# A change to a kernel

A Trainium2 kernel in raw Bass. Each change is traced through the code before it is run; then its result is given, and at the end why.

## The inputs

From the reference program:

~~~python
kernel_name = 'mk_seq_preln_d1_jaxref_r8_93c2b7'
_drawn_inputs = setup_inputs
def setup_inputs(seed: int=0):
    np.random.seed(seed)
    _w = jnp.asarray
    def _L0_attn_setup():
        import jax, jax.numpy as jnp
        import numpy as np
        B, T, D = (2, 256, 128)
        H, DH = (16, 64)
        BASE = 10000.0
        def _rotate_half(u):
            u1, u2 = (u[..., :u.shape[-1] // 2], u[..., u.shape[-1] // 2:])
            return jnp.concatenate((-u2, u1), axis=-1)
        def _rope_cos_sin(seq_len, dim, dtype):
            inv_freq = 1.0 / BASE ** (jnp.arange(0, dim, 2, dtype=jnp.float32) / dim)
            t = jnp.arange(seq_len, dtype=jnp.float32)
            freqs = jnp.einsum('i,j->ij', t, inv_freq)
            emb = jnp.concatenate((freqs, freqs), axis=-1)
            return (emb.astype(dtype), jnp.cos(emb).astype(dtype), jnp.sin(emb).astype(dtype))
        key = jax.random.key(seed)
        k1, k2, k3 = jax.random.split(key, 3)
        x = jax.random.normal(k1, (B, T, D), dtype=jnp.float32)
        qkv_w = jax.random.normal(k2, (3 * H * DH, D), dtype=jnp.float32) * np.sqrt(2.0 / (3 * H * DH))
        out_w = jax.random.normal(k3, (D, H * DH), dtype=jnp.float32) * np.sqrt(2.0 / D)
        return {'x': x, 'qkv_w': qkv_w, 'out_w': out_w}
    _L0_attn_in = _L0_attn_setup()
    def _L0_ffn_setup():
        import jax, jax.numpy as jnp
        import numpy as np
        CAPACITY_FACTOR = 1.25
        key = jax.random.key(seed)
        ks = jax.random.split(key, 6)
        B, S, H, E = (4, 512, 128, 8)
        scale = 1.0 / np.sqrt(H)
        return {'tokens': jax.random.normal(ks[0], (B, S, H), dtype=jnp.float32), 'gate_w': jax.random.normal(ks[1], (E, H), dtype=jnp.float32) * scale, 'w1': jax.random.normal(ks[2], (E, H, H), dtype=jnp.float32) * scale, 'b1': jax.random.normal(ks[3], (E, H), dtype=jnp.float32) * 0.01, 'w2': jax.random.normal(ks[4], (E, H, H), dtype=jnp.float32) * scale, 'b2': jax.random.normal(ks[5], (E, H), dtype=jnp.float32) * 0.01}
    _L0_ffn_in = _L0_ffn_setup()
    _d = {'L0_attn_x': _L0_attn_in['x'], 'L0_attn_qkv_w': _L0_attn_in['qkv_w'], 'L0_attn_out_w': _L0_attn_in['out_w'], 'L0_ffn_gate_w': _L0_ffn_in['gate_w'], 'L0_ffn_w1': _L0_ffn_in['w1'], 'L0_ffn_b1': _L0_ffn_in['b1'], 'L0_ffn_w2': _L0_ffn_in['w2'], 'L0_ffn_b2': _L0_ffn_in['b2']}
    _x0 = _d['L0_attn_x']
    _d['L0_attn_x'] = jax.random.normal(jax.random.fold_in(jax.random.key(seed), 1), (2, 1024, 128), dtype=_x0.dtype)
    del _x0
    return _d
def setup_inputs(seed=0):
    import zlib
    import numpy as np
    out = dict(_drawn_inputs(seed))
    spreads = {}
    factors = {}
    for name, (base, spread) in spreads.items():
        noise = np.random.default_rng([zlib.crc32(name.encode()), seed]).standard_normal(out[name].shape)
        drawn = base * np.exp(spread * noise) if base else spread * noise
        out[name] = jnp.asarray(drawn.astype(out[name].dtype))
    for name, factor in factors.items():
        out[name] = (out[name] * factor).astype(out[name].dtype)
    return out
~~~

## The kernel

This version passes the check below.

~~~python
from contextlib import ExitStack
import concourse.bass as bass
from concourse import mybir
F32 = mybir.dt.float32
F32R = mybir.dt.float32r
BF16 = mybir.dt.bfloat16
I32 = mybir.dt.int32
ALU = mybir.AluOpType
ACT = mybir.ActivationFunctionType
AX = mybir.AxisListType
P = 128
MASKED = -3.0e38
EPS = 1e-5
UNITS = [(0, 0), (0, 1), (1, 0), (1, 1)]
KT = [4, 8, 4, 8]
T_OF = [0, 4, 12, 16]
T_STEP = 24
LAG = 3
S_STEP = 16
SPREADS = 24
X_STEP = 4
J_STEP = 8
def step_order():
    events = [(u, ki) for u in range(4) for ki in range(KT[u])]
    extra = {
        (0, 0): [("J", 0)], (0, 1): [("J", 1)], (0, 2): [("J", 2)], (0, 3): [("Y", 1, 3), ("J", 3)],
        (1, 0): [("J", 4)], (1, 1): [("J", 5)], (1, 2): [("J", 6)], (1, 3): [("J", 7)],
        (1, 4): [("Y", 0, 0)], (1, 5): [("X", 0)], (1, 6): [("X", 1)],
        (2, 1): [("X", 2)], (2, 2): [("X", 3)], (2, 3): [("Y", 0, 1)],
        (3, 3): [("Y", 0, 2)],
    }
    order = []
    for n, (u, ki) in enumerate(events):
        order.append(("T", u, ki))
        order.append(("PV", 1 if n < LAG else 0, *events[n - LAG]))
        ahead = 1 if u == 3 else 0
        if UNITS[u][1] == 1:
            if ki < 4:
                order.append(("S", ahead, (u + 1) % 4, ki))
            if ki == 7:
                order.append(("S", ahead, (u + 2) % 4, 0))
        elif ki < 3:
            order.append(("S", 0, u + 1, ki + 1))
        order += extra.get((u, ki), [])
    return order
def exp_later(order):
    out = []
    held = [("S", 0, 1, 0)]
    for item in order:
        if item[0] == "S" and item[3] < 3:
            held.append(item)
            continue
        out.append(item)
        if item[0] == "T":
            out += held
            held = []
    return out
ORDER = step_order()
ACT_ORDER = exp_later(ORDER)
RING = 3
SHARED = [i for i in ORDER if i[0] in ("T", "J", "X", "Y")]
BANK = {item: n % RING for n, item in enumerate(SHARED)}
def bank_before(item, first, last):
    n, back = SHARED.index(item), 0
    while True:
        n -= 1
        if n < 0:
            if first:
                return None
            n, back = len(SHARED) - 1, 1
        was = SHARED[n]
        absent = (first and was[0] == "Y" and was[1] == 1) or (last and not back and was[0] in ("J", "X"))
        if BANK[was] == BANK[item] and not absent:
            return was, back
def attention_moe_kernel(nc, x, qkv_wT, out_wT, gate_wT, w1T, b1T, w2T, b2, cos, sin, ident_in, mask_in, lower_in, out):
    N, D = x.shape
    TILES = N // P
    B = 2
    QT = TILES // B
    E = gate_wT.shape[1]
    CAP = int(1.25 * N / E)
    PAIRS = qkv_wT.shape[1] // 384
    HEADS = 2 * PAIRS
    STEPS = 2 * PAIRS
    x_v = x.rearrange("(t p) d -> p t d", p=P)
    out_v = out.rearrange("(t p) d -> p t d", p=P)
    with ExitStack() as ctx:
        def sb(name, shape, dt=F32):
            return ctx.enter_context(nc.sbuf_tensor(name, shape, dt))
        def ps(name, shape, dt=F32):
            return ctx.enter_context(nc.psum_tensor(name, shape, dt))
        def sem(name):
            return ctx.enter_context(nc.semaphore(name))
        y = sb("y", [P, TILES, D])
        w_qkv = sb("w_qkv", [P, PAIRS * 384])
        w_out = sb("w_out", [P, HEADS, D])
        w_gate = sb("w_gate", [P, E])
        cos_s = sb("cos_s", [P, QT, 64])
        sin_s = sb("sin_s", [P, QT, 64])
        ident = sb("ident", [P, P])
        mask_f = sb("mask_f", [P, P])
        mask = sb("mask", [P, P], BF16)
        ident_b = sb("ident_b", [P, P], BF16)
        lower = sb("lower", [P, E, E])
        ones = sb("ones", [P, P])
        stats = sb("stats", [P, TILES, 6])
        mean_var = sb("mean_var", [P, TILES, 2])
        ve = sb("ve", [P, TILES])
        sd = sb("sd", [P, TILES])
        r0 = sb("r0", [P, TILES])
        r1 = sb("r1", [P, TILES])
        rstd = sb("rstd", [P, TILES])
        xnT = sb("xnT", [P, N])
        qkv = sb("qkv", [P, QT, 384])
        roped = sb("roped", [P, QT, 256])
        rope_sin = sb("rope_sin", [P, 4, 256])
        qk_pair = sb("qk_pair", [P, 2, 2, 512], F32R)
        q_st = sb("q_st", [P, 2, 2, 1024], F32R)
        k_hi = sb("k_hi", [P, 2, 2, 1024], F32R)
        k_lo = sb("k_lo", [P, 2, 2, 1024], F32R)
        v_st = sb("v_st", [P, 2, QT, 2, P], F32R)
        p0 = sb("p0", [P, 1280])
        p1 = sb("p1", [P, 3328])
        pt_hi0 = sb("pt_hi0", [P, 1408], F32R)
        pt_lo0 = sb("pt_lo0", [P, 1408], F32R)
        pt_hi1 = sb("pt_hi1", [P, 3456], F32R)
        pt_lo1 = sb("pt_lo1", [P, 3456], F32R)
        neg_max = sb("neg_max", [P, S_STEP])
        row_sum = sb("row_sum", [P, 4, 4])
        inv_sum = sb("inv_sum", [P, 4, 4])
        o_t = sb("o_t", [P, 2, 512])
        xn = roped[:, :, :].rearrange("p t (a d) -> p (t a) d", a=2)
        s_ps = ps("s_ps", [P, 2, 1024])
        o_ps = ps("o_ps", [P, 512])
        ring_ps = ps("ring_ps", [P, RING, 512])
        m_ps = ring_ps[:, 0, :]
        load_x = sem("load_x")
        load_c = sem("load_c")
        load_w = sem("load_w")
        load_o = sem("load_o")
        const_ready = sem("const_ready")
        ln_step = sem("ln_step")
        sd_ready = sem("sd_ready")
        xn_ready = sem("xn_ready")
        xn_turned = sem("xn_turned")
        xnT_ready = sem("xnT_ready")
        proj_done = sem("proj_done")
        qkv_ready = sem("qkv_ready")
        rope_part = sem("rope_part")
        rope_ready = sem("rope_ready")
        turned = sem("turned")
        qk_hi_ready = sem("qk_hi_ready")
        qk_ready = sem("qk_ready")
        spread = sem("spread")
        v_hi_ready = sem("v_hi_ready")
        v_ready = sem("v_ready")
        scores_ready = sem("scores_ready")
        max_ready = sem("max_ready")
        probs_ready = sem("probs_ready")
        pt_ready = sem("pt_ready")
        pt_hi_ready = sem("pt_hi_ready")
        pt_split = sem("pt_split")
        pv_done = sem("pv_done")
        o_ready = sem("o_ready")
        y_done = sem("y_done")
        inv_ready = sem("inv_ready")
        y_added = sem("y_added")
        gate_done = sem("gate_done")
        gate_step = sem("gate_step")
        gate_exp = sem("gate_exp")
        gate_shift = sem("gate_shift")
        count_part = sem("count_part")
        count_done = sem("count_done")
        flag_ready = sem("flag_ready")
        stored = sem("stored")
        fw_load = sem("fw_load")
        f_h = sem("f_h")
        f_z = sem("f_z")
        f_e = sem("f_e")
        f_act = sem("f_act")
        f_step = sem("f_step")
        f_y = sem("f_y")
        f_we = sem("f_we")
        f_add = sem("f_add")
        f_end = sem("f_end")
        lg = p0[:, 0:128].rearrange("p (t e) -> p t e", e=E)
        ex = p0[:, 128:256].rearrange("p (t e) -> p t e", e=E)
        pr = p0[:, 256:384].rearrange("p (t e) -> p t e", e=E)
        sel = p0[:, 384:512].rearrange("p (t e) -> p t e", e=E)
        wt = p0[:, 512:640].rearrange("p (t e) -> p t e", e=E)
        g_max = p0[:, 640:656]
        g_sum = p0[:, 656:672]
        g_inv = p0[:, 672:688]
        cnt = p0[:, 688:696]
        keep = p0[:, 696:704]
        any_kept = p0[:, 704:705]
        we = p0[:, 720:736]
        b1c = p0[:, 740:741]
        b2r = p0[0:1, 768:896]
        gt = p1[:, 0:1024].rearrange("p (t e j) -> p t e j", e=E, j=E)
        eq = p1[:, 1024:2048].rearrange("p (t e j) -> p t e j", e=E, j=E)
        z_s = p1[:, 2048:2560]
        e_s = p1[:, 2560:3072]
        w1_s = qkv[:, 0, 0:128]
        w2_s = qkv[:, 0, 128:256]
        hs = o_t[:, 0, :]
        flag = sb("flag", [P, 1], I32)
        def p_off(c, j):
            return sum((4 * c + i + 1) * P for i in range(j))
        def pt_cols(c, ki):
            start = 0
            for k in range(ki + 1):
                first = max(0, k - 4 * c)
                pad = 1 if first == 3 else 0
                width = (4 - first + pad) * P
                if k == ki:
                    return start, width, (first - pad) * P, pad * P
                start += width
        probs = [p0, p1]
        pt_hi = [pt_hi0, pt_hi1]
        pt_lo = [pt_lo0, pt_lo1]
        block = ctx.enter_context(nc.Block())
        def bank(item):
            return ring_ps[:, BANK[item], :]
        def s_cols(u, j):
            wide = UNITS[u][1] == 1
            return s_ps[:, j % 2, :] if wide else s_ps[:, j % 2, 512 * (j // 2):512 * (j // 2) + 512]
        def at(per_step, p, b, i):
            return p * (2 * per_step) + (b * per_step + i)
        def run(eng, step):
            for b in range(B):
                step(0, b, b == 0, False)
            with eng.Fori(1, PAIRS - 1) as p:
                for b in range(B):
                    step(p, b, False, False)
            for b in range(B):
                step(PAIRS - 1, b, False, b == 1)
        def skipped(item, first, last):
            back = item[0] in ("PV", "Y") and item[1] == 1
            ahead = item[0] in ("J", "X") or (item[0] == "S" and item[1] == 1)
            return (first and back) or (last and ahead)
        @block.sync
        def _(sp):
            sp.dma_start(y[:, 0:QT, :], x_v[:, 0:QT, :]).then_inc(load_x, 16)
            sp.dma_start(y[:, QT:TILES, :], x_v[:, QT:TILES, :]).then_inc(load_x, 16)
            sp.dma_start(ident[:, :], ident_in).then_inc(load_c, 16)
            sp.dma_start(w_qkv[:, :], qkv_wT).then_inc(load_w, 16)
            sp.dma_start(cos_s[:, :, :], cos).then_inc(load_c, 16)
            sp.dma_start(sin_s[:, :, :], sin).then_inc(load_c, 16)
            sp.dma_start(mask_f[:, :], mask_in).then_inc(load_c, 16)
            sp.dma_start(lower[:, :, :], lower_in).then_inc(load_c, 16)
            sp.dma_start(w_out[0:64, :, :], out_wT).then_inc(load_o, 16)
            sp.dma_start(w_out[64:128, :, :], out_wT).then_inc(load_o, 16)
            sp.dma_start(w_gate[:, :], gate_wT).then_inc(load_o, 16)
            def spread_step(p, b):
                for hf in range(2):
                    cols = slice(512 * hf, 512 * hf + 512)
                    for k in range(2):
                        sp.wait_ge(qk_ready, at(X_STEP, p, b, 2 * hf + k + 1))
                        for h in range(2):
                            for part in range(2):
                                src = qk_pair[64 * h:64 * h + 64, k, part, :].bitcast(F32)
                                if k:
                                    dst = (k_lo if part else k_hi)[:, b, h, cols].bitcast(F32)
                                    sp.dma_start(dst[0:64, :], src).then_inc(spread, 16)
                                    sp.dma_start(dst[64:128, :], src).then_inc(spread, 16)
                                else:
                                    dst = q_st[64 * part:64 * part + 64, b, h, cols].bitcast(F32)
                                    sp.dma_start(dst, src).then_inc(spread, 16)
            for b in range(B):
                spread_step(0, b)
            with sp.Fori(1, PAIRS) as p:
                for b in range(B):
                    spread_step(p, b)
            sp.wait_ge(y_added, 4 * STEPS)
            sp.dma_start(out_v, y[:, :, :]).then_inc(stored, 16)
            sp.wait_ge(stored, 16)
            sp.wait_ge(flag_ready, 1)
            kept = sp.value_load(flag[0:1, 0:1], min_val=0, max_val=1)
            with sp.If(kept):
                def load_expert(e):
                    sp.dma_start(w1_s, w1T[bass.ds(e, 1)].rearrange("a h f -> (a h) f")).then_inc(fw_load, 16)
                    sp.dma_start(w2_s, w2T[bass.ds(e, 1)].rearrange("a f g -> (a f) g")).then_inc(fw_load, 16)
                    sp.dma_start(b1c, b1T[bass.ds(e, 1)].rearrange("a f o -> (a f) o")).then_inc(fw_load, 16)
                    sp.dma_start(b2r, b2[bass.ds(e, 1)]).then_inc(fw_load, 16)
                load_expert(0)
                with sp.Fori(1, E) as e:
                    sp.wait_ge(f_add, e * 4)
                    load_expert(e)
                sp.wait_ge(f_add, 4 * E)
                sp.dma_start(out_v, y[:, :, :]).then_inc(stored, 16)
                sp.wait_ge(stored, 32)
            sp.nop()
        @block.gpsimd
        def _(pool):
            def rope(p, b, first):
                for hf in range(2):
                    t0 = 4 * hf
                    src = qkv[:, t0:t0 + 4, 0:256].rearrange("p t (s d) -> p t s d", d=64)
                    dst = roped[:, t0:t0 + 4, :].rearrange("p t (s d) -> p t s d", d=64)
                    by_sin = rope_sin[:, :, :].rearrange("p t (s d) -> p t s d", d=64)
                    def table(tab, lo, n):
                        return tab[:, t0:t0 + 4, lo:lo + n].unsqueeze(2).to_broadcast([P, 4, 4, n])
                    pool.wait_ge(qkv_ready, at(J_STEP, p, b, 4 * hf + 4))
                    if first:
                        pool.wait_ge(load_c, 16 * 5)
                        pool.wait_ge(xn_turned, 4)
                    else:
                        pool.wait_ge(turned, at(X_STEP, p, b - 1, 2 * hf + 2))
                    pool.tensor_tensor(dst, src, table(cos_s, 0, 64), ALU.mult).then_inc(rope_part, 1)
                    if hf or not first:
                        pool.wait_ge(rope_ready, at(2, p, b, hf))
                    pool.tensor_tensor(by_sin[:, :, :, 0:32], src[:, :, :, 32:64], table(sin_s, 0, 32),
                                       ALU.mult).then_inc(rope_part, 1)
                    pool.tensor_tensor(by_sin[:, :, :, 32:64], src[:, :, :, 0:32], table(sin_s, 32, 32),
                                       ALU.mult).then_inc(rope_part, 1)
                    pool.wait_ge(rope_part, at(6, p, b, 3 * hf + 3))
                    pool.tensor_tensor(dst, dst, by_sin, ALU.add).then_inc(rope_ready, 1)
            def values(p, b, reused):
                v = qkv[:, :, 256:384].rearrange("p t (h d) -> p t h d", d=64)
                if reused:
                    pool.wait_ge(pv_done, at(4, p, b - 2, 4))
                dst = v_st[:, b, :, :, :]
                pool.tensor_tensor(dst[:, :, :, 0:64], v, ones[:, 0:1].unsqueeze(2).unsqueeze(3).to_broadcast(
                    [P, QT, 2, 64]), ALU.mult).then_inc(v_hi_ready, 1)
                pool.wait_ge(v_hi_ready, at(1, p, b, 1))
                pool.tensor_tensor(dst[:, :, :, 64:128], v, dst[:, :, :, 0:64], ALU.subtract).then_inc(v_ready, 1)
            pool.wait_ge(const_ready, 7)
            for b in range(B):
                rope(0, b, b == 0)
                values(0, b, False)
            with pool.Fori(1, PAIRS) as p:
                for b in range(B):
                    rope(p, b, False)
                    values(p, b, True)
        @block.scalar
        def _(act):
            def deviation(n):
                act.wait_ge(ln_step, n)
                nc.scalar.activation(sd[:, :], ve[:, :], ACT.Sqrt).then_inc(sd_ready, 1)
            def xn_copy(n0):
                for g in range(4):
                    act.wait_ge(xn_turned, n0 + g + 1)
                    nc.scalar.activation(xnT[:, 512 * g:512 * g + 512], ring_ps[:, g % 2, :],
                                         ACT.Copy).then_inc(xnT_ready, 1)
            def project(p, b, t, first):
                if t == 0 and not first:
                    act.wait_ge(rope_ready, at(2, p, b, 0))
                    act.wait_ge(v_ready, at(1, p, b, 0))
                act.wait_ge(proj_done, at(J_STEP, p, b, t + 1))
                nc.scalar.activation(qkv[:, t, :], bank(("J", t))[:, 0:384], ACT.Copy).then_inc(qkv_ready, 1)
            def high(p, b, xi, first):
                hf, k = xi // 2, xi % 2
                if not (first and hf == 0):
                    act.wait_ge(spread, 16 * at(SPREADS, p, b, hf * SPREADS // 2))
                act.wait_ge(turned, at(X_STEP, p, b, xi + 1))
                nc.scalar.activation(qk_pair[:, k, 0, :], bank(("X", xi)), ACT.Copy,
                                     scale=1.0 if k else 0.125).then_inc(qk_hi_ready, 1)
            def exps(p, b, u, j, early):
                c = UNITS[u][1]
                w = (4 * c + j + 1) * P
                if j == 0 and not early:
                    act.wait_ge(pt_ready, at(T_STEP, p, b, [-8, 0, 4, 12][u]))
                act.wait_ge(max_ready, at(S_STEP, p, b, 4 * u + j + 1))
                o = p_off(c, j)
                nc.scalar.activation(probs[c][:, o:o + w], s_cols(u, j)[:, 0:w], ACT.Exp,
                                     bias=neg_max[:, 4 * u + j:4 * u + j + 1],
                                     accum_out=row_sum[:, u, j:j + 1]).then_inc(probs_ready, 1)
            def step(p, b, first, last):
                start = first or (isinstance(p, int) and p == 0)
                pend = []
                for item in ACT_ORDER:
                    if skipped(item, first, last):
                        continue
                    if item[0] == "T":
                        _, u, ki = item
                        c = UNITS[u][1]
                        if ki == 0 and not (first and u < 2):
                            act.wait_ge(pv_done, at(4, p, b, u - 1))
                        act.wait_ge(pt_ready, at(T_STEP, p, b, T_OF[u] + ki + 1))
                        o, w, _, pad = pt_cols(c, ki)
                        nc.scalar.activation(pt_hi[c][:, o + pad:o + w], bank(item)[:, 0:w - pad],
                                             ACT.Copy).then_inc(pt_hi_ready, 1)
                    elif item[0] == "PV":
                        _, d, u, ki = item
                        if ki == KT[u] - 1:
                            if not (first and d == 0 and u < 2):
                                act.wait_ge(y_done, at(4, p, b - d, u - 1))
                            act.wait_ge(pv_done, at(4, p, b - d, u + 1))
                            nc.scalar.activation(o_t[:, u % 2, :], o_ps[:, :], ACT.Copy).then_inc(o_ready, 1)
                    elif item[0] == "S":
                        _, d, u, j = item
                        exps(p, b + d, u, j, first and d == 0 and u < 2)
                    elif item[0] == "J":
                        project(p, b + 1, item[1], False)
                    elif item[0] == "X":
                        high(p, b + 1, item[1], False)
            deviation(1)
            xn_copy(0)
            for t in range(QT):
                project(0, 0, t, True)
            for xi in range(X_STEP):
                high(0, 0, xi, True)
            for j in range(4):
                exps(0, 0, 0, j, True)
            run(act, step)
            act.wait_ge(y_done, 4 * STEPS - 2)
            act.wait_ge(pv_done, 4 * STEPS)
            nc.scalar.activation(o_t[:, 1, :], o_ps[:, :], ACT.Copy).then_inc(o_ready, 1)
            deviation(2)
            xn_copy(4)
            act.wait_ge(gate_shift, 1)
            nc.scalar.activation(ex, lg, ACT.Exp).then_inc(gate_exp, 1)
            act.wait_ge(flag_ready, 1)
            kept = act.value_load(flag[0:1, 0:1], min_val=0, max_val=1)
            with act.If(kept):
                with act.Fori(0, E) as e:
                    act.wait_ge(fw_load, e * 64 + 64)
                    for g in range(4):
                        act.wait_ge(f_h, e * 4 + (g + 1))
                        nc.scalar.activation(z_s, o_ps[:, :], ACT.Identity, bias=b1c).then_inc(f_z, 1)
                        act.wait_ge(f_z, e * 4 + (g + 1))
                        nc.scalar.activation(e_s, z_s, ACT.Exp, scale=-1.0).then_inc(f_e, 1)
            act.nop()
        @block.vector
        def _(dve):
            def layernorm(k):
                for t in range(TILES):
                    nc.vector.bn_stats(stats[:, t, :], y[:, t, :]).then_inc(gate_step, 1)
                dve.wait_ge(gate_step, link[0] + TILES)
                for t in range(TILES):
                    nc.vector.bn_aggr(mean_var[:, t, :], stats[:, t, :]).then_inc(gate_step, 1)
                dve.wait_ge(gate_step, link[0] + 2 * TILES)
                link[0] += 2 * TILES
                nc.vector.tensor_scalar(ve[:, :], mean_var[:, :, 1], EPS, None, ALU.add).then_inc(ln_step, 1)
                dve.wait_ge(sd_ready, k)
                after(nc.vector.reciprocal(r0[:, :], sd[:, :]))
                after(nc.vector.tensor_tensor(r1[:, :], r0[:, :], r0[:, :], ALU.mult))
                after(nc.vector.tensor_tensor(r1[:, :], r1[:, :], ve[:, :], ALU.mult))
                after(nc.vector.tensor_scalar(r1[:, :], r1[:, :], -0.5, 1.5, ALU.mult, ALU.add))
                after(nc.vector.tensor_tensor(rstd[:, :], r0[:, :], r1[:, :], ALU.mult))
                for t in range(TILES):
                    ins = nc.vector.tensor_scalar(xn[:, t, :], y[:, t, :], mean_var[:, t, 0:1], rstd[:, t:t + 1],
                                                  ALU.subtract, ALU.mult)
                    ins.then_inc(xn_ready, 1)
            link = [0]
            def after(ins):
                ins.then_inc(gate_step, 1)
                link[0] += 1
                dve.wait_ge(gate_step, link[0])
            def low(p, b, xi):
                k = xi % 2
                dve.wait_ge(qk_hi_ready, at(X_STEP, p, b, xi + 1))
                nc.vector.scalar_tensor_tensor(out=qk_pair[:, k, 1, :], in0=bank(("X", xi)),
                                               scalar=1.0 if k else 0.125, in1=qk_pair[:, k, 0, :],
                                               op0=ALU.mult, op1=ALU.subtract).then_inc(qk_ready, 1)
            def maxes(p, b, u, j):
                w = (4 * UNITS[u][1] + j + 1) * P
                dve.wait_ge(scores_ready, at(S_STEP, p, b, 4 * u + j + 1))
                nc.vector.tensor_reduce(neg_max[:, 4 * u + j:4 * u + j + 1], s_cols(u, j)[:, 0:w], AX.X, ALU.max,
                                        negate=True).then_inc(max_ready, 1)
            def add_y(p, b, u, item):
                c = UNITS[u][1]
                dve.wait_ge(probs_ready, at(S_STEP, p, b, 4 * u + 4))
                nc.vector.reciprocal(inv_sum[:, u, :], row_sum[:, u, :]).then_inc(inv_ready, 1)
                dve.wait_ge(inv_ready, at(4, p, b, u + 1))
                dve.wait_ge(y_done, at(4, p, b, u + 1))
                for j in range(4):
                    rows = y[:, QT * (b % 2) + 4 * c + j, :]
                    ins = nc.vector.scalar_tensor_tensor(out=rows, in0=bank(item)[:, j * P:(j + 1) * P],
                                                         scalar=inv_sum[:, u, j:j + 1], in1=rows,
                                                         op0=ALU.mult, op1=ALU.add)
                ins.then_inc(y_added, 1)
            def step(p, b, first, last):
                for item in ORDER:
                    if skipped(item, first, last):
                        continue
                    if item[0] == "T":
                        _, u, ki = item
                        c = UNITS[u][1]
                        o, w, _, pad = pt_cols(c, ki)
                        dve.wait_ge(pt_hi_ready, at(T_STEP, p, b, T_OF[u] + ki + 1))
                        nc.vector.tensor_tensor(pt_lo[c][:, o + pad:o + w], bank(item)[:, 0:w - pad],
                                                pt_hi[c][:, o + pad:o + w], ALU.subtract).then_inc(pt_split, 1)
                    elif item[0] == "S":
                        maxes(p, b + item[1], item[2], item[3])
                    elif item[0] == "Y":
                        if not (first and item[1] == 0 and item[2] == 0):
                            dve.wait_ge(y_added, at(4, p, b - item[1], item[2]))
                        add_y(p, b - item[1], item[2], item)
                    elif item[0] == "X":
                        low(p, b + 1, item[1])
            nc.vector.memset(ones[:, :], 1.0).then_inc(const_ready, 1)
            for t in (pt_hi0, pt_lo0, pt_hi1, pt_lo1):
                n = t.shape[1]
                nc.vector.memset(t[:, n - 256:n - 128].bitcast(F32), 0.0).then_inc(const_ready, 1)
            dve.wait_ge(load_c, 16 * 5)
            nc.vector.tensor_copy(mask[:, :], mask_f[:, :]).then_inc(const_ready, 1)
            nc.vector.tensor_copy(ident_b[:, :], ident[:, :]).then_inc(const_ready, 1)
            dve.wait_ge(load_x, 32)
            layernorm(1)
            for xi in range(X_STEP):
                low(0, 0, xi)
            for j in range(4):
                maxes(0, 0, 0, j)
            maxes(0, 0, 1, 0)
            run(dve, step)
            dve.wait_ge(y_added, 4 * STEPS - 1)
            add_y(PAIRS - 1, 1, 3, ("Y", 1, 3))
            dve.wait_ge(y_added, 4 * STEPS)
            layernorm(2)
            dve.wait_ge(gate_done, 1)
            logits = m_ps[:, 0:TILES * E].rearrange("p (t e) -> p t e", e=E)
            wide = [P, TILES, E]
            after(nc.vector.tensor_reduce(g_max, logits, AX.X, ALU.max))
            nc.vector.tensor_tensor(lg, logits, g_max.unsqueeze(2).to_broadcast(wide), ALU.subtract).then_inc(gate_shift, 1)
            dve.wait_ge(gate_exp, 1)
            after(nc.vector.tensor_reduce(g_sum, ex, AX.X, ALU.add))
            after(nc.vector.reciprocal(g_inv, g_sum))
            after(nc.vector.tensor_tensor(pr, ex, g_inv.unsqueeze(2).to_broadcast(wide), ALU.mult))
            other = pr.unsqueeze(2).to_broadcast([P, TILES, E, E])
            own = pr.unsqueeze(3).to_broadcast([P, TILES, E, E])
            nc.vector.tensor_tensor(gt, other, own, ALU.is_gt).then_inc(gate_step, 1)
            link[0] += 1
            after(nc.vector.tensor_tensor(eq, other, own, ALU.is_equal))
            after(nc.vector.tensor_tensor(eq, eq, lower[:, :, :].unsqueeze(1).to_broadcast([P, TILES, E, E]), ALU.mult))
            after(nc.vector.tensor_tensor(gt, gt, eq, ALU.add))
            after(nc.vector.tensor_reduce(sel, gt, AX.X, ALU.add))
            after(nc.vector.tensor_scalar(sel, sel, 2.0, None, ALU.is_lt))
            nc.vector.tensor_reduce(cnt, sel.rearrange("p t e -> p e t"), AX.X, ALU.add).then_inc(count_part, 1)
            dve.wait_ge(count_done, 1)
            after(nc.vector.tensor_scalar(keep, m_ps[:, 256:256 + E], float(CAP), None, ALU.is_le))
            after(nc.vector.tensor_reduce(any_kept, keep, AX.X, ALU.max))
            nc.vector.tensor_copy(flag[:, :], any_kept).then_inc(flag_ready, 1)
            dve.wait_ge(flag_ready, 1)
            kept = dve.value_load(flag[0:1, 0:1], min_val=0, max_val=1)
            with dve.If(kept):
                after(nc.vector.tensor_tensor(sel, sel, keep.unsqueeze(1).to_broadcast(wide), ALU.mult))
                after(nc.vector.tensor_tensor(wt, pr, sel, ALU.mult))
                with dve.Fori(0, E) as e:
                    nc.vector.tensor_copy(we.unsqueeze(2), wt[:, :, bass.ds(e, 1)]).then_inc(f_we, 1)
                    for g in range(4):
                        dve.wait_ge(f_e, e * 4 + (g + 1))
                        nc.vector.tensor_scalar(e_s, e_s, 1.0, None, ALU.add).then_inc(f_step, 1)
                        dve.wait_ge(f_step, e * 8 + (2 * g + 1))
                        nc.vector.reciprocal(e_s, e_s).then_inc(f_step, 1)
                        dve.wait_ge(f_step, e * 8 + (2 * g + 2))
                        nc.vector.tensor_tensor(hs, z_s, e_s, ALU.mult).then_inc(f_act, 1)
                        dve.wait_ge(f_we, e + 1)
                        dve.wait_ge(f_y, e * 4 + (g + 1))
                        for j in range(4):
                            rows = y[:, 4 * g + j, :]
                            ins = nc.vector.scalar_tensor_tensor(out=rows, in0=m_ps[:, j * P:(j + 1) * P],
                                                                 scalar=we[:, 4 * g + j:4 * g + j + 1], in1=rows,
                                                                 op0=ALU.mult, op1=ALU.add)
                        ins.then_inc(f_add, 1)
                        dve.wait_ge(f_add, e * 4 + (g + 1))
            dve.nop()
        @block.tensor
        def _(pe):
            def turn_xn(n0):
                for g in range(4):
                    pe.wait_ge(xn_ready, n0 + 4 * g + 4)
                    if g >= 2:
                        pe.wait_ge(xnT_ready, n0 // 4 + g - 1)
                    for t in range(4):
                        mm = nc.tensor.transpose(ring_ps[:, g % 2, t * P:(t + 1) * P], xn[:, 4 * g + t, :], ident[:, :])
                    mm.then_inc(xn_turned, 1)
            def taken(p, b, item):
                if item[0] == "T":
                    pe.wait_ge(pt_split, at(T_STEP, p, b, T_OF[item[1]] + item[2] + 1))
                elif item[0] == "J":
                    pe.wait_ge(qkv_ready, at(J_STEP, p, b, item[1] + 1))
                elif item[0] == "X":
                    pe.wait_ge(qk_ready, at(X_STEP, p, b, item[1] + 1))
                else:
                    pe.wait_ge(y_added, at(4, p, b, item[2] + 1))
            def bank_free(p, b, item, first, last):
                before = bank_before(item, first, last)
                if before is None:
                    pe.wait_ge(qk_ready, X_STEP)
                    return
                was, back = before
                own = {"T": 0, "J": 1, "X": 1, "Y": -was[1] if was[0] == "Y" else 0}[was[0]]
                taken(p, b - back + own, was)
            def project(p, b, t):
                w = w_qkv[:, bass.ds(p * 384, 384)] if b < 2 else w_qkv[:, bass.ds(p * 384 + 384, 384)]
                col = (QT * (b % 2) + t) * P
                nc.tensor.matmul(bank(("J", t))[:, 0:384], xnT[:, col:col + P], w, start=True, stop=True).then_inc(proj_done, 1)
            def turn(p, b, xi):
                hf, k = xi // 2, xi % 2
                pe.wait_ge(rope_ready, at(2, p, b, hf + 1))
                for t in range(4):
                    src = roped[:, 4 * hf + t, k * P:(k + 1) * P]
                    mm = nc.tensor.transpose(bank(("X", xi))[:, t * P:(t + 1) * P], src, ident[:, :])
                mm.then_inc(turned, 1)
            def scores(p, b, u, j, early):
                h, c = UNITS[u]
                qt = 4 * c + j
                width = (qt + 2) // 2 * 2 * P
                if not early:
                    back = 4 if c == 0 and j >= 2 else 2
                    pe.wait_ge(probs_ready, at(S_STEP, p, b, 4 * u + j + 1 - back))
                if j == 0:
                    pe.wait_ge(spread, 16 * at(SPREADS, p, b, SPREADS // 2 * (c + 1)))
                q = q_st[:, b % 2, h, qt * P:(qt + 1) * P]
                for lo in range(0, width, 512):
                    hi = min(lo + 512, width)
                    diag = lo <= qt * P < hi
                    o = s_cols(u, j)[:, lo:hi]
                    nc.tensor.matmul(o, q, k_hi[:, b % 2, h, lo:hi], start=True, stop=False)
                    mm = nc.tensor.matmul(o, q, k_lo[:, b % 2, h, lo:hi], start=False, stop=not diag)
                mm = nc.tensor.matmul(s_cols(u, j)[:, qt * P:(qt + 1) * P], ident_b[:, :], mask[:, :],
                                      start=False, stop=True)
                mm.then_inc(scores_ready, 1)
            def values(p, b, u, ki):
                h, c = UNITS[u]
                pe.wait_ge(pt_split, at(T_STEP, p, b, T_OF[u] + ki + 1))
                o, w, first_col, _ = pt_cols(c, ki)
                v = v_st[:, b % 2, ki, h, :]
                last = ki == KT[u] - 1
                nc.tensor.matmul(o_ps[:, first_col:512], v, pt_hi[c][:, o:o + w], start=(ki == 0), stop=False)
                mm = nc.tensor.matmul(o_ps[:, first_col:512], v, pt_lo[c][:, o:o + w], start=False, stop=last)
                if last:
                    mm.then_inc(pv_done, 1)
            def output(p, b, u, item):
                h = UNITS[u][0]
                pe.wait_ge(o_ready, at(4, p, b, u + 1))
                head = p * 2 + h if b >= 0 else p * 2 + (h - 2)
                w = w_out[:, bass.ds(head, 1), :].rearrange("p a d -> p (a d)")
                for j in range(4):
                    mm = nc.tensor.matmul(bank(item)[:, j * P:(j + 1) * P], o_t[:, u % 2, j * P:(j + 1) * P], w,
                                          start=True, stop=True)
                mm.then_inc(y_done, 1)
            def step(p, b, first, last):
                for item in ORDER:
                    if skipped(item, first, last):
                        continue
                    if item[0] in ("T", "J", "X", "Y"):
                        bank_free(p, b, item, first, last)
                    if item[0] == "T":
                        _, u, ki = item
                        c = UNITS[u][1]
                        if ki == 0:
                            pe.wait_ge(probs_ready, at(S_STEP, p, b, 4 * u + 4))
                        j0 = max(0, ki - 4 * c)
                        for j in range(j0, 4):
                            o = p_off(c, j) + ki * P
                            mm = nc.tensor.transpose(bank(item)[:, (j - j0) * P:(j - j0 + 1) * P],
                                                     probs[c][:, o:o + P], ident[:, :])
                        mm.then_inc(pt_ready, 1)
                    elif item[0] == "PV":
                        _, d, u, ki = item
                        if ki == 0:
                            if not (first and u == 0):
                                pe.wait_ge(o_ready, at(4, p, b, u))
                            if u == 0:
                                pe.wait_ge(v_ready, at(1, p, b, 1))
                        values(p, b - d, u, ki)
                    elif item[0] == "S":
                        scores(p, b + item[1], item[2], item[3], False)
                    elif item[0] == "J":
                        project(p, b + 1, item[1])
                    elif item[0] == "X":
                        turn(p, b + 1, item[1])
                    elif item[0] == "Y":
                        output(p, b - item[1], item[2], item)
            pe.wait_ge(load_c, 16 * 5)
            turn_xn(0)
            pe.wait_ge(xnT_ready, 4)
            pe.wait_ge(load_w, 16)
            pe.wait_ge(load_o, 48)
            pe.wait_ge(const_ready, 7)
            for t in range(QT):
                for was in range(t):
                    if BANK["J", was] == BANK["J", t]:
                        taken(0, 0, ("J", was))
                project(0, 0, t)
            taken(0, 0, ("J", QT - 1))
            for xi in range(X_STEP):
                for was in range(xi):
                    if BANK["X", was] == BANK["X", xi]:
                        taken(0, 0, ("X", was))
                turn(0, 0, xi)
            for j in range(4):
                scores(0, 0, 0, j, True)
            scores(0, 0, 1, 0, False)
            run(pe, step)
            for ki in range(8 - LAG, 8):
                values(PAIRS - 1, 1, 3, ki)
            pe.wait_ge(y_added, 4 * STEPS - 1)
            pe.wait_ge(pt_split, T_STEP * STEPS)
            output(PAIRS - 1, 1, 3, ("Y", 1, 3))
            pe.wait_ge(y_added, 4 * STEPS)
            turn_xn(TILES)
            pe.wait_ge(xnT_ready, 8)
            for t in range(TILES):
                mm = nc.tensor.matmul(m_ps[:, t * E:(t + 1) * E], xnT[:, t * P:(t + 1) * P], w_gate[:, :],
                                      start=True, stop=True)
            mm.then_inc(gate_done, 1)
            pe.wait_ge(count_part, 1)
            nc.tensor.matmul(m_ps[:, 256:256 + E], ones[:, :], cnt, start=True, stop=True).then_inc(count_done, 1)
            pe.wait_ge(flag_ready, 1)
            kept = pe.value_load(flag[0:1, 0:1], min_val=0, max_val=1)
            with pe.If(kept):
                with pe.Fori(0, E) as e:
                    pe.wait_ge(fw_load, e * 64 + 64)
                    for g in range(4):
                        nc.tensor.matmul(o_ps[:, :], w1_s, xnT[:, 512 * g:512 * g + 512],
                                         start=True, stop=True).then_inc(f_h, 1)
                        pe.wait_ge(f_act, e * 4 + (g + 1))
                        for j in range(4):
                            o = m_ps[:, j * P:(j + 1) * P]
                            nc.tensor.matmul(o, hs[:, j * P:(j + 1) * P], w2_s, start=True, stop=False)
                            mm = nc.tensor.matmul(o, ones[0:1, :], b2r, start=False, stop=True)
                        mm.then_inc(f_y, 1)
                        pe.wait_ge(f_add, e * 4 + (g + 1))
            pe.nop()
def kernel(L0_attn_x, L0_attn_qkv_w, L0_attn_out_w, L0_ffn_gate_w, L0_ffn_w1, L0_ffn_b1, L0_ffn_w2, L0_ffn_b2):
    import numpy as np
    import concourse.bacc as bacc
    from concourse.bass_utils import run_bass_kernel_spmd
    f32 = np.float32
    nb, T, D = L0_attn_x.shape
    N = nb * T
    E = L0_ffn_gate_w.shape[0]
    HD = L0_attn_out_w.shape[1]
    DH = 64
    pairs = HD // 128
    c = np.ascontiguousarray
    inv_freq = (f32(1.0) / np.power(f32(10000.0), np.arange(0, DH, 2, dtype=f32) / f32(DH))).astype(f32)
    freqs = np.arange(T, dtype=f32)[:, None] * inv_freq[None, :]
    cosv, sinv = np.cos(freqs).astype(f32), np.sin(freqs).astype(f32)
    cos = np.concatenate([cosv, cosv], 1).reshape(T // 128, 128, DH).transpose(1, 0, 2)
    sin = np.concatenate([-sinv, sinv], 1).reshape(T // 128, 128, DH).transpose(1, 0, 2)
    arrays = {
        "x": c(np.asarray(L0_attn_x).reshape(N, D)),
        "qkv_wT": c(np.asarray(L0_attn_qkv_w).reshape(3, pairs, 128, D).transpose(3, 1, 0, 2).reshape(D, 3 * HD)),
        "out_wT": c(np.asarray(L0_attn_out_w).reshape(D, HD // DH, DH).transpose(2, 1, 0)),
        "gate_wT": c(np.asarray(L0_ffn_gate_w).T),
        "w1T": c(np.asarray(L0_ffn_w1).transpose(0, 2, 1)),
        "b1T": c(np.asarray(L0_ffn_b1).reshape(E, D, 1)),
        "w2T": c(np.asarray(L0_ffn_w2).transpose(0, 2, 1)),
        "b2": c(np.asarray(L0_ffn_b2)),
        "cos": c(cos),
        "sin": c(sin),
        "ident_in": np.eye(128, dtype=f32),
        "mask_in": np.triu(np.full((128, 128), MASKED, dtype=f32), 1),
        "lower_in": c(np.broadcast_to(np.tril(np.ones((E, E), dtype=f32), -1), (128, E, E))),
    }
    nc = bacc.Bacc("TRN2", target_bir_lowering=False, num_devices=1)
    args = [nc.dram_tensor(f"in_{k}", a.shape, mybir.dt.from_np(a.dtype), kind="ExternalInput").ap()
            for k, a in arrays.items()]
    out = nc.dram_tensor("out_y", (N, D), F32, kind="ExternalOutput").ap()
    attention_moe_kernel(nc, *args, out)
    r = run_bass_kernel_spmd(nc, [{f"in_{k}": a for k, a in arrays.items()}], core_ids=[0])
    return r.results[0]["out_y"].reshape(nb, T, D)
~~~

## The check

Each version is built for the chip and then run in the instruction-level simulator with its race detector on. The run must end, and the outputs must be finite and agree with the reference within bounds. A version can fail by a data race, a semaphore race, a deadlock, NaN or inf, wrong values, a read of memory that it has not written, or a refusal by the build. The simulator fills memory that was never written with NaN and refuses most reads of bytes that still belong to an earlier tile. The race detector takes semaphore waits and drains, with what follows from them, as order. Queue order serves between TensorE's matmuls and transposes, except in the row-tile case below; on another engine it does not order a compute instruction's write after an earlier compute instruction's read, whatever the distance. It also counts as data races, when nothing orders them, two engines on one PSUM bank and 32-partition quadrant, reads included; two matmuls from different row tiles of one tiling mode into one bank and quadrant; and two Pool instructions in which different Q7 cores both read or both write the same 16 partitions, the cores being counted from each operand's start partition. A wait on an engine's compute instruction covers its earlier compute instructions. Most reads of SBUF or PSUM bytes last written under another tensor's name are refused, padding included.

## Change 1, to the kernel above

~~~diff
--- before.py
+++ after.py
@@ -17,7 +17,7 @@
 T_STEP = 24
 LAG = 3
 S_STEP = 16
-SPREADS = 24
+SPREADS = 8
 X_STEP = 4
 J_STEP = 8
 def step_order():
@@ -114,10 +114,9 @@
         qkv = sb("qkv", [P, QT, 384])
         roped = sb("roped", [P, QT, 256])
         rope_sin = sb("rope_sin", [P, 4, 256])
-        qk_pair = sb("qk_pair", [P, 2, 2, 512], F32R)
+        qk_pair = sb("qk_pair", [P, 2, 2, 2, 512], F32R)
         q_st = sb("q_st", [P, 2, 2, 1024], F32R)
-        k_hi = sb("k_hi", [P, 2, 2, 1024], F32R)
-        k_lo = sb("k_lo", [P, 2, 2, 1024], F32R)
+        k_st = sb("k_st", [P, 2, 2, 2, 1024], F32R)
         v_st = sb("v_st", [P, 2, QT, 2, P], F32R)
         p0 = sb("p0", [P, 1280])
         p1 = sb("p1", [P, 3328])
@@ -151,7 +150,7 @@
         turned = sem("turned")
         qk_hi_ready = sem("qk_hi_ready")
         qk_ready = sem("qk_ready")
-        spread = sem("spread")
+        spread = [sem(f"spread_half{hf}") for hf in range(2)]
         v_hi_ready = sem("v_hi_ready")
         v_ready = sem("v_ready")
         scores_ready = sem("scores_ready")
@@ -258,15 +257,14 @@
                     for k in range(2):
                         sp.wait_ge(qk_ready, at(X_STEP, p, b, 2 * hf + k + 1))
                         for h in range(2):
-                            for part in range(2):
-                                src = qk_pair[64 * h:64 * h + 64, k, part, :].bitcast(F32)
+                            rows = slice(64 * h, 64 * h + 64)
+                            for half in (slice(0, 64), slice(64, 128)):
                                 if k:
-                                    dst = (k_lo if part else k_hi)[:, b, h, cols].bitcast(F32)
-                                    sp.dma_start(dst[0:64, :], src).then_inc(spread, 16)
-                                    sp.dma_start(dst[64:128, :], src).then_inc(spread, 16)
+                                    sp.dma_start(k_st[half, b, h, :, cols].bitcast(F32),
+                                                 qk_pair[rows, hf, 1, :, :].bitcast(F32)).then_inc(spread[hf], 16)
                                 else:
-                                    dst = q_st[64 * part:64 * part + 64, b, h, cols].bitcast(F32)
-                                    sp.dma_start(dst, src).then_inc(spread, 16)
+                                    sp.dma_start(q_st[half, b, h, cols].bitcast(F32),
+                                                 qk_pair[rows, hf, 0, half.start // 64, :].bitcast(F32)).then_inc(spread[hf], 16)
             for b in range(B):
                 spread_step(0, b)
             with sp.Fori(1, PAIRS) as p:
@@ -351,10 +349,10 @@
                 nc.scalar.activation(qkv[:, t, :], bank(("J", t))[:, 0:384], ACT.Copy).then_inc(qkv_ready, 1)
             def high(p, b, xi, first):
                 hf, k = xi // 2, xi % 2
-                if not (first and hf == 0):
-                    act.wait_ge(spread, 16 * at(SPREADS, p, b, hf * SPREADS // 2))
+                if not first:
+                    act.wait_ge(spread[hf], 16 * at(SPREADS, p, b, 0))
                 act.wait_ge(turned, at(X_STEP, p, b, xi + 1))
-                nc.scalar.activation(qk_pair[:, k, 0, :], bank(("X", xi)), ACT.Copy,
+                nc.scalar.activation(qk_pair[:, hf, k, 0, :], bank(("X", xi)), ACT.Copy,
                                      scale=1.0 if k else 0.125).then_inc(qk_hi_ready, 1)
             def exps(p, b, u, j, early):
                 c = UNITS[u][1]
@@ -449,10 +447,10 @@
                 link[0] += 1
                 dve.wait_ge(gate_step, link[0])
             def low(p, b, xi):
-                k = xi % 2
+                hf, k = xi // 2, xi % 2
                 dve.wait_ge(qk_hi_ready, at(X_STEP, p, b, xi + 1))
-                nc.vector.scalar_tensor_tensor(out=qk_pair[:, k, 1, :], in0=bank(("X", xi)),
-                                               scalar=1.0 if k else 0.125, in1=qk_pair[:, k, 0, :],
+                nc.vector.scalar_tensor_tensor(out=qk_pair[:, hf, k, 1, :], in0=bank(("X", xi)),
+                                               scalar=1.0 if k else 0.125, in1=qk_pair[:, hf, k, 0, :],
                                                op0=ALU.mult, op1=ALU.subtract).then_inc(qk_ready, 1)
             def maxes(p, b, u, j):
                 w = (4 * UNITS[u][1] + j + 1) * P
@@ -602,14 +600,14 @@
                     back = 4 if c == 0 and j >= 2 else 2
                     pe.wait_ge(probs_ready, at(S_STEP, p, b, 4 * u + j + 1 - back))
                 if j == 0:
-                    pe.wait_ge(spread, 16 * at(SPREADS, p, b, SPREADS // 2 * (c + 1)))
+                    pe.wait_ge(spread[c], 16 * at(SPREADS, p, b, SPREADS))
                 q = q_st[:, b % 2, h, qt * P:(qt + 1) * P]
                 for lo in range(0, width, 512):
                     hi = min(lo + 512, width)
                     diag = lo <= qt * P < hi
                     o = s_cols(u, j)[:, lo:hi]
-                    nc.tensor.matmul(o, q, k_hi[:, b % 2, h, lo:hi], start=True, stop=False)
-                    mm = nc.tensor.matmul(o, q, k_lo[:, b % 2, h, lo:hi], start=False, stop=not diag)
+                    nc.tensor.matmul(o, q, k_st[:, b % 2, h, 0, lo:hi], start=True, stop=False)
+                    mm = nc.tensor.matmul(o, q, k_st[:, b % 2, h, 1, lo:hi], start=False, stop=not diag)
                 mm = nc.tensor.matmul(s_cols(u, j)[:, qt * P:(qt + 1) * P], ident_b[:, :], mask[:, :],
                                       start=False, stop=True)
                 mm.then_inc(scores_ready, 1)
~~~

### Trace

1. The diff in order.
   - `SPREADS` goes from 24 to 8.
   - `qk_pair` gains a half axis, `[P, 2, 2, 2, 512]`. `k_hi` and `k_lo` merge into `k_st` `[P, 2, 2, 2, 1024]`.
   - `spread` becomes two semaphores, one per half.
   - `spread_step` issues one K DMA carrying hi and lo together, plus the Q DMAs, on `spread[hf]`.
   - `high` waits on `spread[hf]` at offset 0 and writes `qk_pair[:, hf, k, 0, :]`.
   - `low` reads and writes the `hf` slice.
   - `scores` waits on `spread[c]` and reads `k_st[..., 0, ...]` and `k_st[..., 1, ...]`.

2. Space. `k_st` is 32768 bytes per partition, which equals the old pair. `qk_pair` grows from 8192 to 16384. Running sum in bytes:
   - y 8192, w_qkv 12288, w_out 8192, w_gate 32: 28704.
   - cos and sin 4096, ident and mask_f 1024, the two bf16 tensors 512, lower 256, ones 512: 35104.
   - stats 384, mean_var 128, five [P,16] tensors 320: 35936.
   - xnT 8192, qkv 12288, roped 8192, rope_sin 4096: 68704.
   - qk_pair 16384, q_st 16384, k_st 32768, v_st 16384: 150624.
   - p0 5120, p1 13312, pt tensors 11264 and 27648: 207968.
   - three small ones 192, o_t 4096, flag 4: 212260.

   The Trainium skill's SBUF page gives 224 KiB minus 16 KiB of descriptor scratch, about 208 KiB, or 212992 bytes. Only a few hundred bytes remain. The sum fits, narrowly. A further builder reservation is not visible in the code.

3. Does the count of 8 match the increments? Per step and half: k=0 gives 2 heads × 2 halves = 4 DMAs, and k=1 gives 4. Eight DMAs of 16 make 128. `at(8, p, b, 8)` at p=0, b=0 is 8, so the wait is 128. At p=3, b=1 it is 48+8+8=64, so 1024. At p=7, b=1 it is 112+8+8=128, so 2048 after 16 steps. The totals agree exactly.

4. Is the data movement equal to the former? For Q, `half.start // 64` is 0 or 1, so hi lands on partitions 0–63 and lo on 64–127, as before. For K, the source `qk_pair[rows, hf, 1, :, :]` is [64, 2, 512] and the destination `k_st[half, b, h, :, cols]` is [64, 2, 512]. Both 64-row halves receive hi at index 0 and lo at index 1. Partitions come from dim 0 alone, later dims stay inside the row, and the bitcast keeps four bytes. `scores` multiplies the stacked q by index 0 then index 1, the same sum. Every byte of `k_st` a score reads is covered by two halves, both parts and both column ranges.

5. Could a score read half-loaded columns? Unit 0 (c=0) reads columns up to 512 and waits `spread[0]`. Unit 1 (c=1) reads up to 1024 but waits only `spread[1]`. Half 0 is covered because PE already waited `spread[0]` at unit 0, j=0 of that same step: the prologue issues `scores(0, 0, 0, ...)` before `scores(0, 0, 1, 0, False)`, and in the loop `("S", 1, 0, 0)` comes at (3,0) while `("S", 1, 1, 0)` comes at (3,7). The wait held PE's queue, so it persists. Units 2 and 3 repeat values already met, and all 8 DMAs include both heads.

6. Can mixed increments meet a wait early? The Trainium skill's DMA page warns that two in-flight DMAs sharing a semaphore can fill a partial count. For half hf, step n+1's first DMA waits for `qk_ready` of xi=2hf, which follows `high`, which waited `spread[hf] >= 128(n+1)`, the full total of steps 0 to n. So 128(n+1) can only be reached by the completion of all those DMAs. No partial-total wait exists. The k=1 `high` repeats a value its own engine has passed; increments beyond it cannot alter that.

7. Does a later step's increment overtake a PE wait? Unit 3, j=0 of step n is issued at (1,7), after X0 and X1 of step n+1. It waits `spread[1]`, and half 1's X2 and X3 come at (2,1) and (2,2), later on PE. Unit 2, j=0 waits `spread[0]` at (1,0), ahead of X0 at (1,5). Each wait precedes the following increments on its own semaphore.

8. Reuse of `qk_pair`. `high(n+1, xi)` overwrites the slice that step n's DMAs read; the full wait covers all eight reads. `low` of step n also read part 0; those DMAs followed `qk_ready` for that xi, so the chain includes it. `low` writes part 1 after `qk_hi_ready`, hence after the same wait. For `first`, no wait is made for either half; the former wait at xi=2 protected a shared slice, which is now separate, so nothing earlier touches it. The PSUM read remains behind `turned`.

9. Reuse of `q_st` and `k_st`. Step n+2 writes the buffer of step n. Its X items are turned by PE during step n+1, after every score of step n (the last at (2,2) of step n). `turned`, `qk_hi_ready`, `qk_ready` then lead to SP. Write after write over the same buffer is ordered by ACT's full `spread[hf]` wait. Closed.

10. Progress. SP follows qk_ready 1, 2, 3, 4 per step; ACT waits only for DMAs of the previous step, already enabled by completed X items. Half 0 no longer holds up half 1. No cycle appears. No other line uses `k_hi`, `k_lo` or the old scalar `spread`.

11. Weighing: every data and semaphore suspicion closes. The riskiest new access is unit 1's read of half 0's `k_st` behind only `spread[1]`, closed by PE's earlier unit 0 wait `spread[c]` with c=0. The remaining doubt is the few hundred bytes of free SBUF. The forecast is a pass.

Verdict before the run: it passes the check (chance of passing: 85 in 100).

### Result

The version passed the check.

## Why change 1 passed

A near version failed with a semaphore race:

~~~text
SemaphoreRace: PE (I-2740) waits for semaphore $117 spread >= 128, which can be met by SP (I-64) (incremented it to 16), SP (I-65) (incremented it to 32), SP (I-66) (incremented it to 48), SP (I-67) (incremented it to 64), SP (I-69) (incremented it to 80), SP (I-70) (incremented it to 96), SP (I-71) (incremented it to 112), SP (I-72) (incremented it to 128) and also by SP (I-65) (incremented it to 32), SP (I-66) (incremented it to 48), SP (I-67) (incremented it to 64), SP (I-69) (incremented it to 80), SP (I-70) (incremented it to 96), SP (I-71) (incremented it to 112), SP (I-72) (incremented it to 128), SP (I-74) (incremented it to 144): on hardware the wait may pass after either.
~~~

From that version to this one:

~~~diff
--- before.py
+++ after.py
@@ -18,5 +18,5 @@
 LAG = 3
 S_STEP = 16
-SPREADS = 16
+SPREADS = 8
 X_STEP = 4
 J_STEP = 8
@@ -151,5 +151,5 @@
         qk_hi_ready = sem("qk_hi_ready")
         qk_ready = sem("qk_ready")
-        spread = sem("spread")
+        spread = [sem(f"spread_half{hf}") for hf in range(2)]
         v_hi_ready = sem("v_hi_ready")
         v_ready = sem("v_ready")
@@ -262,8 +262,8 @@
                                 if k:
                                     sp.dma_start(k_st[half, b, h, :, cols].bitcast(F32),
-                                                 qk_pair[rows, hf, 1, :, :].bitcast(F32)).then_inc(spread, 16)
+                                                 qk_pair[rows, hf, 1, :, :].bitcast(F32)).then_inc(spread[hf], 16)
                                 else:
                                     sp.dma_start(q_st[half, b, h, cols].bitcast(F32),
-                                                 qk_pair[rows, hf, 0, half.start // 64, :].bitcast(F32)).then_inc(spread, 16)
+                                                 qk_pair[rows, hf, 0, half.start // 64, :].bitcast(F32)).then_inc(spread[hf], 16)
             for b in range(B):
                 spread_step(0, b)
@@ -351,5 +351,5 @@
                 hf, k = xi // 2, xi % 2
                 if not first:
-                    act.wait_ge(spread, 16 * at(SPREADS, p, b - 1, (hf + 1) * SPREADS // 2))
+                    act.wait_ge(spread[hf], 16 * at(SPREADS, p, b, 0))
                 act.wait_ge(turned, at(X_STEP, p, b, xi + 1))
                 nc.scalar.activation(qk_pair[:, hf, k, 0, :], bank(("X", xi)), ACT.Copy,
@@ -601,5 +601,5 @@
                     pe.wait_ge(probs_ready, at(S_STEP, p, b, 4 * u + j + 1 - back))
                 if j == 0:
-                    pe.wait_ge(spread, 16 * at(SPREADS, p, b, SPREADS // 2 * (c + 1)))
+                    pe.wait_ge(spread[c], 16 * at(SPREADS, p, b, SPREADS))
                 q = q_st[:, b % 2, h, qt * P:(qt + 1) * P]
                 for lo in range(0, width, 512):
~~~

The place most easily broken is the count on `spread`. `qk_pair` now has a slice per half, so ACT need not wait between halves, and the DMAs of half 0 and half 1 of one step can be in flight together. On one shared semaphore a wait for half 0's total is then a partial total of what may be running.

The near version shows this: PE's wait for `spread >= 128` could be met by I-64 to I-67 and I-69 to I-72, or without I-64 and with I-74. I-74 is likely half 1's first DMA. The wait could pass while a half 0 DMA is unfinished.

In this version `.then_inc(spread[hf], 16)` separates the halves. Per half, the next step's first DMA needs `qk_ready`, which follows `high`, whose `act.wait_ge(spread[hf], 16 * at(SPREADS, p, b, 0))` asks for every earlier increment on that semaphore. So `spread[c] >= 128(n+1)` has one set of increments that can meet it.

The deciding rule is in the message and also in the Trainium skill's DMA page, which says DMAs in flight on one semaphore can fill each other's count. In the kernel before the change, `high` waited for the first half's 12 DMAs before refilling the shared `qk_pair`, which protected the single semaphore.

On a chip. No chip run of this version is shown, and a pass in the simulator leaves that open.

The trace in hindsight. Step 6 decided it: each wait asks for the full total of its own half, and ACT's wait gates the next increments. Step 3's counts recompute: 8 DMAs per half, 128, 1024 at p=3, b=1, and 2048 after 16 steps. Step 5's cover for half 0 also holds, since PE waits `spread[0]` at unit 0 before unit 1.

Step 2's sum of 212260 bytes recounts. Its doubt about a further builder reservation was an unseen matter; the pass settles that the build found room.

To carry over. When a change lets two groups of DMAs be in flight together, check for every wait on their semaphore that each increment it does not count is ordered after the wait or after the increments it counts, or that each group has its own semaphore and the same holds on it.
